# A change to a kernel

A Trainium2 kernel in raw Bass. Each change is traced through the code before it is run; then its result is given, and at the end why.

## The inputs

From the reference program:

~~~python
kernel_name = 'mk_gnn_ffn_d1_gnn_r8_648e0a'
~~~

The reference program's inputs, by name, type and shape:

~~~text
x: float32 [6250, 256]
src: int32 [106250]
dst: int32 [106250]
L0_gnn_Wq: float32 [256, 25]
L0_gnn_bq: float32 [25]
L0_gnn_Wk: float32 [256, 25]
L0_gnn_bk: float32 [25]
L0_ffn_gamma: float32 [256]
L0_ffn_beta: float32 [256]
L0_ffn_Wr: float32 [256, 8]
L0_ffn_br: float32 [8]
L0_ffn_W1: float32 [8, 256, 512]
L0_ffn_b1: float32 [8, 512]
L0_ffn_W2: float32 [8, 512, 256]
L0_ffn_b2: float32 [8, 256]
~~~

## The kernel

This version passes the check below. Parts that the changes do not touch are left out, as marked.

~~~python
import concourse.bass as bass
from concourse import mybir
from contextlib import ExitStack
F32 = mybir.dt.float32
BF16 = mybir.dt.bfloat16
I32 = mybir.dt.int32
I16 = mybir.dt.int16
U32 = mybir.dt.uint32
ALU = mybir.AluOpType
ACT = mybir.ActivationFunctionType
X_AXIS = mybir.AxisListType.X
XY_AXIS = mybir.AxisListType.XY
AT_LEAST = "sem-ge"
P = 128
N = 6250
D = 256
S = 25
E_IN = 106250
NE = 8
H = 512
EPS = 1e-5
NT = -(-N // P)
LAST = N - (NT - 1) * P
CH = 7
NCH = NT // CH
CHROWS = CH * P
NULL_T = NT
NTX = NT + 1
PAD_DST = NT * P - 1
G = 4
GE = G * P
NG = -(-E_IN // GE)
GP = NG // 2
FULLP = E_IN // (2 * GE)
RESTE = E_IN - FULLP * 2 * GE
BAND = P // G
ROW = D + 1 + S
W1COLS = D + 1
# ... lines 39 to 44 stand in the diff
BIG = 1e30
DK = 5.0
CAP = 6528
ST = 256
MROW = D + 4
XE_ROWS = NE * CAP
OUT_ROWS = N + ST
def build(nc, x, src, dst, Wq, bq, Wk, bk, gamma, beta, Wr, br, W1, b1, W2, b2, out):
    ctx = ExitStack()
    with ctx:
        def sb(name, shape, dt=F32):
            return ctx.enter_context(nc.sbuf_tensor(name, shape, dt))
        def sem(name):
            return ctx.enter_context(nc.semaphore(name))
        ctx.enter_context(nc.allow_non_contiguous_dma(reason="small columns of weights"))
# ... lines 60 to 66 stand in the diff
        dstcol = sb("dstcol", [P, NG, G])
        ident = sb("ident", [P, P])
        pen = sb("pen", [P, P], BF16)
        tri = sb("tri", [P, P], BF16)
        ones = sb("ones", [P, P])
        ones_b = sb("ones_b", [P, P], BF16)
        iota8 = sb("iota8", [P, NE])
        ecap = sb("ecap", [P, NE])
        tok = sb("tok", [P, NT])
        itemidx = sb("itemidx", [P, ICOLS])
# ... lines 77 to 83 stand in the diff
        brb = sb("brb", [P, NE])
        wrg = sb("wrg", [P, 2, NE])
        lbias = sb("lbias", [P, NE])
        betas = sb("betas", [P, 2, P])
        gcol = sb("gcol", [P, 2])
        bcol = sb("bcol", [P, 2])
# ... lines 90 to 95 stand in the diff
        w2s = arena_b[:, 2048:4096].rearrange("p (e c d) -> p e c d", e=2, c=4)
        b2b = arena_b[:, 4096:6144].rearrange("p (e d) -> p e d", e=NE)
        b1c = arena_b[:, 6144:6144 + 4 * NE]
        xrows = arena_b[:, 6400:6400 + 2 * MROW].rearrange("p (k r) -> p k r", k=2)
        xT = arena_b[:, 7000:7512].rearrange("p (c n) -> p c n", c=2)
        hT = arena_b[:, 7600:8624].rearrange("p (m n) -> p m n", m=4)
# ... lines 102 to 113 stand in the diff
        xnT = arena_a[:, 7300:7300 + 2 * D].rearrange("p (b c n) -> p b c n", b=2, c=2)
        xlT = sb("xlT", [P, 2, 2, P])
        st = sb("st", [P, 2, CH, 6])
        mv = sb("mv", [P, 2, CH, 2])
        lnv = sb("lnv", [P, 2, CH])
        rstd = sb("rstd", [P, 2, CH])
        gmax = sb("gmax", [P, 2])
        gmin = sb("gmin", [P, 2])
        ghl = sb("ghl", [P, 2, 2], I32)
# ... lines 123 to 129 left out
        diag = sb("diag", [P, 4, GP])
# ... lines 131 to 162 left out
        cnt_i = sb("cnt_i", [1, NE], I32)
        nst_i = sb("nst_i", [1, NE], I32)
# ... lines 165 to 167 left out
        eend = sb("eend", [1, NE + 1], I32)
# ... lines 169 to 171 left out
        wtok = sb("wtok", [P, 2])
        tokB = sb("tokB", [P, 2], I32)
        b1e = sb("b1e", [P, 4])
        ps = ctx.enter_context(nc.psum_tensor("pb", [P, 8 * 512], F32))
        pb = [ps[:, i * 512:(i + 1) * 512] for i in range(8)]
# ... lines 177 to 192 stand in the diff
        s_qs = sem("s_qs"); s_qt = sem("s_qt"); s_qTs = sem("s_qTs"); s_kts = sem("s_kts"); s_mask = sem("s_mask")
        s_sc = sem("s_sc"); s_mx = sem("s_mx"); s_mn = sem("s_mn"); s_nb = sem("s_nb"); s_md = sem("s_md")
        s_ms = sem("s_ms"); s_p = sem("s_p"); s_al = sem("s_al"); s_pt = sem("s_pt"); s_pts = sem("s_pts")
        s_pv = sem("s_pv"); s_acc = sem("s_acc")
        tk_v = sem("tk_v"); tk_a = sem("tk_a"); tk_p = sem("tk_p"); tk_g = sem("tk_g"); tk_s = sem("tk_s")
        a_x = [sem(f"a_x{i}") for i in range(2)]
        a_o = [sem(f"a_o{i}") for i in range(2)]
        a_v = sem("a_v"); a_wr = sem("a_wr"); a_lb = sem("a_lb"); a_x2 = sem("a_x2"); a_rl = sem("a_rl")
        a_st = sem("a_st"); a_mv = sem("a_mv"); a_ln = sem("a_ln"); a_rs = sem("a_rs")
        a_xn = sem("a_xn"); a_tp = sem("a_tp"); a_ev = sem("a_ev"); a_lg = sem("a_lg"); a_df = sem("a_df")
        a_ex = sem("a_ex"); a_as = sem("a_as"); a_pos = sem("a_pos"); a_slot = sem("a_slot")
        a_sc = [sem(f"a_sc{i}") for i in range(2)]
        a_cnt = sem("a_cnt"); a_tail = sem("a_tail")
        b_w = [sem(f"b_w{i}") for i in range(2)]
        b_c = sem("b_c"); b_v = sem("b_v"); b_rl = sem("b_rl"); b_eq = sem("b_eq"); b_ws = sem("b_ws")
        b_tl = sem("b_tl"); b_tok = sem("b_tok"); b_b1 = sem("b_b1"); b_xt = sem("b_xt"); b_xe = sem("b_xe")
        b_h = sem("b_h"); b_g = sem("b_g"); b_y = sem("b_y"); b_meta = sem("b_meta")
        b_ys = sem("b_ys"); b_yb = sem("b_yb"); b_sc = [sem(f"b_sc{i}") for i in range(2)]
# ... lines 211 to 230 left out
        def last_quad(eng):
            return eng.value_load(incl_i[0:1, NG + 1:NG + 2], min_val=NG // 4 - 1, max_val=NG * NT // 4)
        def counter(eng, k):
            known = {}
            def number(j):
                if j not in known:
                    known[j] = 4 * k + j if isinstance(k, int) else eng.to_reg(k * 4 + j)
                return known[j]
            return number
        def expert_ends(eng, e):
            lo = eng.value_load(eend[0:1, bass.ds(e, 1)], min_val=0, max_val=NE * 25)
            hi = eng.value_load(eend[0:1, bass.ds(e + 1, 1)], min_val=1, max_val=NE * 25)
            return lo, hi
        def x_tiles(ap, lo, n):
# ... lines 245 to 276 stand in the diff
                sp.sem_inc(xg_free, 1)
                sp.dma_start(idx[:, (v + AHEAD) % ISLOTS, :], srccol[:, bass.ds(g + AHEAD, 1), :].rearrange("p o g -> p (o g)"))\
                    .then_inc(s_idx[(v + AHEAD) % ISLOTS], 16)
            def load_x(c, b, last=False):
                if not last:
                    sp.dma_start(xr[:, b, :, :], x_tiles(x, c * CHROWS, CH)).then_inc(a_x[b], 16)
                else:
                    sp.dma_start(xr[:, b, 0:CH - 1, :], x_tiles(x, c * CHROWS, CH - 1)).then_inc(a_x[b], 16)
                    sp.dma_start(xr[0:LAST, b, CH - 1, :], x[(NT - 1) * P:N, :]).then_inc(a_x[b], 16)
            sp.wait_ge(s_m0, 1)
            load_x(0, 0)
            load_x(1, 1)
            with sp.Fori(0, NG // ISLOTS - 1) as k:
# ... lines 290 to 292 left out
            sp.wait_ge(s_acc, n_items + 2)
# ... lines 294 to 332 left out
            with sp.Fori(0, NE) as e:
                lo, hi = expert_ends(sp, e)
                first = sp.snap(e * CAP - lo * ST)
                with sp.Fori(lo, hi) as i:
# ... lines 337 to 340 left out
                    sp.dma_start(xrows[:, :, :], xe_dram[bass.ds(row, ST), :]
                                 .rearrange("(k p) r -> p k r", p=P)).then_inc(b_rl, 16)
            hi = sp.value_load(eend[0:1, NE:NE + 1], min_val=1, max_val=NE * 25)
            sp.wait_ge(b_xt, hi)
            sp.wait_ge(b_meta, hi)
            sp.sem_inc(tk_s, 1)
            sp.dma_start(xrows[:, :, :], xe_dram[0:ST, :].rearrange("(k p) r -> p k r", p=P)).then_inc(b_rl, 16)
            sp.wait_ge(b_rl, hi * 16 + 16)
            sp.sem_inc(tk_s, 1)
            for k in range(2):
                sp.wait_ge(b_sc[k], hi * 16 + 16)
                sp.sem_inc(tk_s, 1)
        @block.gpsimd
# ... lines 354 to 359 stand in the diff
            cst(g.memset(ones_b[:, :], 1.0))
            cst(g.memset(tri[:, :], 1.0))
            cst(g.memset(vmask[:, :], 1.0))
            cst(g.memset(tail[:, :, :], 0.0))
            g.wait_ge(s_cst, 7)
            g.affine_select(out=ident[:, :], in_=ident[:, :], compare_op=ALU.not_equal, fill=1.0, base=0,
                            pattern=[[-1, P]], channel_multiplier=1).then_inc(s_id, 1)
            g.affine_select(out=pen[:, :], in_=pen[:, :], compare_op=ALU.not_equal, fill=-BIG, base=0,
                            pattern=[[-1, P]], channel_multiplier=1).then_inc(s_id, 1)
            g.affine_select(out=tri[:, :], in_=tri[:, :], compare_op=ALU.is_gt, fill=0.0, base=0,
                            pattern=[[1, P]], channel_multiplier=-1).then_inc(s_id, 1)
            g.affine_select(out=vmask[:, :], in_=vmask[:, :], compare_op=ALU.is_ge, fill=0.0, base=LAST - 1,
                            pattern=[[0, 1]], channel_multiplier=-1).then_inc(s_id, 1)
            g.iota(tail[:, :, D:D + 1], [[P, 2]], base=N, channel_multiplier=1,
                   allow_small_or_imprecise_dtypes=True).then_inc(s_id, 1)
            g.memset(tail[:, :, D + 3:D + 4], -1.0).then_inc(s_id, 1)
            g.iota(itemidx[:, :], [[P, ICOLS]], base=0, channel_multiplier=1,
                   allow_small_or_imprecise_dtypes=True).then_inc(s_id, 1)
            g.iota(iota8[:, :], [[1, NE]], base=0, channel_multiplier=0,
                   allow_small_or_imprecise_dtypes=True).then_inc(s_id, 1)
            g.iota(ecap[:, :], [[CAP, NE]], base=0, channel_multiplier=0,
                   allow_small_or_imprecise_dtypes=True).then_inc(s_id, 1)
            g.iota(tok[:, :], [[P, NT]], base=0, channel_multiplier=1,
                   allow_small_or_imprecise_dtypes=True).then_inc(s_id, 1)
            g.memset(acc[:, NULL_T, :], 0.0).then_inc(s_id, 1)
            g.memset(m_all[:, NULL_T:NTX], 0.0).then_inc(s_id, 1)
            g.iota(iota_p[:, :], [[1, P]], base=0, channel_multiplier=0,
# ... lines 387 to 403 stand in the diff
                slot = v % XSLOTS
                g.wait_ge(s_idx[v], 16 * (k + 1))
                g.wait_ge(xg_free, gr + 1)
                g.sem_inc(tk_g, 1)
                for j in range(G):
                    g.indirect_dma_start(
                        out=xg[:, slot * G + j, :], out_offset=None, in_=rows_dram[:, :],
                        in_offset=bass.IndirectOffsetOnAxis(ap=idx[:, v, j:j + 1], axis=0)).then_inc(s_g[slot], 16)
                if not first:
                    landed = ISLOTS // XSLOTS * k + (v - 1) // XSLOTS + 1
                    g.wait_ge(s_g[(v - 1) % XSLOTS], 16 * G * landed)
# ... lines 415 to 450 left out
            def add_rows(e):
                lo, hi = expert_ends(g, e)
                for k in range(2):
                    g.wait_ge(b_sc[k], lo * 16 + 16)
                    g.sem_inc(tk_g, 1)
                with g.Fori(lo, hi) as i:
                    for k in range(2):
                        g.wait_ge(b_yb, i * 2 + k + 1)
                        g.sem_inc(tk_g, 1)
                        g.indirect_dma_start(
                            out=out[:, :], in_=ybuf[:, k, :], in_offset=None,
                            out_offset=bass.IndirectOffsetOnAxis(ap=tokB[:, k:k + 1], axis=0),
                            compute_op=ALU.add).then_inc(b_sc[k], 16)
            add_rows(0)
            with g.Fori(0, NE // 2 - 1) as k:
                for b in range(2):
                    load_w(2 * k + 2 + b, b)
                    add_rows(2 * k + 1 + b)
# ... lines 469 to 491 stand in the diff
            v.wait_ge(s_rawf, 2)
            dg = rawf[0:GP, 1, :].rearrange("p (h n) -> p h n", h=2)
            v.tensor_reduce(gmin[0:GP, :], dg, axis=X_AXIS, op=ALU.min).then_inc(s_eng0, 1)
            v.tensor_reduce(gmax[0:GP, :], dg, axis=X_AXIS, op=ALU.max).then_inc(s_eng0, 1)
            v.wait_ge(s_eng0, 2)
            v.tensor_copy(ghl[0:GP, 0, :], gmax[0:GP, :]).then_inc(s_eng0, 1)
            v.tensor_copy(ghl[0:GP, 1, :], gmin[0:GP, :]).then_inc(s_eng0, 1)
            v.wait_ge(s_eng0, 4)
            v.tensor_scalar(ghl[0:GP, :, :], ghl[0:GP, :, :], 7, None, ALU.arith_shift_right).then_inc(s_eng0, 1)
            v.wait_ge(s_eng0, 5)
            v.tensor_copy(ghf[0:GP, 1, :], ghl[0:GP, 1, :]).then_inc(s_eng0, 1)
            v.tensor_tensor(ghf[0:GP, 0, :], ghl[0:GP, 0, :], ghl[0:GP, 1, :], ALU.subtract).then_inc(s_eng0, 1)
            v.wait_ge(s_eng0, 7)
            v.tensor_scalar(ghf[0:GP, 0, :], ghf[0:GP, 0, :], 1.0, None, ALU.add).then_inc(s_grp, 1)
            v.wait_ge(s_grp, 1)
            v.wait_ge(s_id, 12)
            for k in range(2):
# ... lines 509 to 562 stand in the diff
            v.tensor_tensor(basef[:, :], incl[:, :], cntb[:, 0, :], ALU.subtract).then_inc(s_eng0, 1)
            v.tensor_copy(incl_i[:, 0:NG], incl[0:1, :]).then_inc(s_eng0, 1)
            for o, more in ((NG, 3), (NG + 2, P + 5)):
                v.tensor_scalar(incl_i[:, o:o + 1], incl[0:1, NG - 1:NG], float(more), None, ALU.add).then_inc(s_ci, 1)
            v.wait_ge(s_ci, 2)
# ... lines 568 to 570 left out
            v.tensor_scalar(incl_i[:, NG + 1:NG + 2], incl_i[:, NG:NG + 1], -1.0, None, ALU.add).then_inc(s_ci, 1)
            v.wait_ge(s_eng0, 10)
            v.tensor_tensor(delta[:, :], cntb[:, 1, :], basef[:, :], ALU.subtract).then_inc(s_eng0, 1)
            v.wait_ge(s_eng0, 11)
            v.tensor_scalar(stepw[:, 0:1], delta[:, 0:1], 1.0, float(TBITS), ALU.mult, ALU.add).then_inc(s_eng0, 1)
            v.tensor_tensor(stepw[:, 1:NG], delta[:, 1:NG], delta[:, 0:NG - 1], ALU.subtract).then_inc(s_eng0, 1)
            v.wait_ge(s_eng0, 13)
            v.tensor_scalar(stepw[:, 1:NG], stepw[:, 1:NG], float(TBITS), None, ALU.add).then_inc(s_eng0, 1)
            v.wait_ge(s_eng0, 14)
# ... lines 580 to 582 left out
            with v.Fori(0, columns) as c:
                free = v.to_reg(c + 1)
                v.scalar_tensor_tensor(out=gsel[:, :], in0=basef[:, :], scalar=col(itemidx, c), in1=stepw[:, :],
                                       op0=ALU.is_le, op1=ALU.mult, accum_out=col(icode, c))\
                    .wait_op(s_gs, free, AT_LEAST).then_inc(s_gs, 1)
            v.wait_ge(s_gs, columns + 1)
            v.sem_inc(tk_v, 1)
            v.tensor_tensor(icode[:, :], icode[:, :], itemidx[:, :], ALU.add).then_inc(s_eng0, 1)
            v.tensor_scalar(ivalid[:, :], itemidx[:, :], incl[:, NG - 1:NG], None, ALU.is_lt).then_inc(s_eng0, 1)
            null = float(NULL_T + TBITS * (NG - 1))
            v.wait_ge(s_eng0, 16)
# ... lines 594 to 614 stand in the diff
                for j in range(G):
                    ins = v.tensor_scalar(mask[:, i % 2, j, :], iota_p[:, :], first_node[:, bass.ds(t, 1)],
# ... lines 617 to 623 stand in the diff
                v.wait_ge(s_sc, done)
                v.tensor_reduce(mx[:, :], score_banks[:, :, :], axis=XY_AXIS, op=ALU.max).then_inc(s_mx, 1)
                v.tensor_tensor(mnew[:, :], m_all[:, bass.ds(tile(i), 1)], mx[:, :], ALU.max)\
                    .wait_op(s_mx, done, AT_LEAST).then_inc(s_mn, 1)
                v.wait_ge(s_mn, done)
                v.tensor_scalar(nbias[:, i % 2:i % 2 + 1], mnew[:, :], -1.0 / DK, None, ALU.mult).then_inc(s_nb, 1)
            def keep_maximum(i, t, before, done):
                m = m_all[:, bass.ds(t, 1)]
                ins = v.tensor_tensor(mdiff[:, i % 2:i % 2 + 1], m, mnew[:, :], ALU.subtract)
                if before is not None:
                    ins.wait_op(s_al, before, AT_LEAST)
                ins.then_inc(s_md, 1)
                v.tensor_tensor(m, m, mnew[:, :], ALU.max).wait_op(s_md, done, AT_LEAST).then_inc(s_ms, 1)
            def quad(k):
                cnt = counter(v, k)
                tile, group, _ = item_reader(v, k)
                for i in range(4):
                    first = isinstance(k, int) and i == 0
# ... lines 642 to 782 left out
            def finish(e, i):
# ... lines 784 to 794 left out
                for k in range(2):
                    ins = v.tensor_tensor(ysum[:, k, :], pb[3 + k][:, 0:D],
                                          b2b[:, bass.ds(e, 1), :].rearrange("p o d -> p (o d)"), ALU.add)
                    if k == 0:
                        ins.wait_op(b_y, one, AT_LEAST)
                    ins.then_inc(b_ys, 1)
                for k in range(2):
# ... lines 802 to 804 left out
                    v.tensor_scalar(ybuf[:, k, :], ysum[:, k, :], wsel[:, k:k + 1], None, ALU.mult).then_inc(b_yb, 1)
            v.wait_ge(a_tail, 16 * (3 + NE + 2 * NE))
            meta(16)
            with v.Fori(0, NE) as e:
                lo, hi = expert_ends(v, e)
                with v.Fori(lo, hi) as i:
                    finish(e, i)
# ... lines 812 to 818 stand in the diff
                         (bqk[:, S:2 * S], bk.partition_broadcast(P)),
                         (wr[:, :, :], Wr.rearrange("(c p) e -> p c e", p=P)),
                         (brb[:, :], br.partition_broadcast(P)),
# ... lines 822 to 871 stand in the diff
                a.wait_ge(xg_ready, ready)
                a.sem_inc(tk_a, 1)
                nc.scalar.copy(qs[:, :, 0:S], xg[:, bass.ds(slot, G), W1COLS:ROW]).then_inc(s_qs, 1)
            def copy_qT(ahead):
                a.wait_ge(s_qt, ahead)
                nc.scalar.copy(qT[:, :], pb[0][:, 0:P]).then_inc(s_qTs, 1)
            def exponentials(i, done):
                a.wait_ge(s_nb, done)
                nc.scalar.activation(prob[:, :].rearrange("p (j n) -> p j n", j=G),
                                     score_banks[:, :, :], ACT.Exp, bias=nbias[:, i % 2:i % 2 + 1],
                                     scale=1.0 / DK).then_inc(s_p, 1)
            def scale_and_copy(i, done):
# ... lines 884 to 887 left out
                nc.scalar.copy(probT[:, i % 2, :], pb[2][:, :]).then_inc(s_pts, 1)
# ... lines 889 to 934 left out
            def xT_copy(ready):
                a.wait_ge(b_xt, ready)
                for h in range(2):
                    nc.scalar.activation(xT[:, h, :], pb[0][:, h * ST:(h + 1) * ST], ACT.Identity,
                                         bias=bcol[:, h:h + 1], scale=gcol[:, h:h + 1]).then_inc(b_xe, 1)
            xT_copy(1)
            with a.Fori(0, NE) as e:
                lo, hi = expert_ends(a, e)
                a.wait_ge(b_g, lo * 4)
                a.sem_inc(tk_a, 1)
                nc.scalar.copy(b1e[:, :], b1c[:, bass.ds(e * 4, 4)]).then_inc(b_b1, 1)
                a.wait_ge(b_b1, e + 1)
                a.sem_inc(tk_a, 1)
                with a.Fori(lo, hi) as i:
                    rows_ready = [a.to_reg(i * 4 + m + 1) for m in range(4)]
                    ready = a.to_reg(i + 2)
                    for m in range(4):
                        a.wait_ge(b_h, rows_ready[m])
                        nc.scalar.activation(hT[:, m, :], hidden_bank[m][:, 0:ST], ACT.Gelu,
                                             bias=b1e[:, m:m + 1]).then_inc(b_g, 1)
                    xT_copy(ready)
        @block.tensor
# ... lines 957 to 964 stand in the diff
                for k in range(2):
                    for j in range(G):
                        last = nc.tensor.transpose(pb[6 + k][:, j * GP:(j + 1) * GP],
                                                   rawf[0:GP, k, (h * G + j) * P:(h * G + j + 1) * P], ident[0:GP, 0:GP])
# ... lines 969 to 1016 stand in the diff
            def scores(i, done, taken=None):
                pe.wait_ge(s_mask, done)
                if taken is not None:
                    pe.wait_ge(s_p, taken)
                for j in range(G):
                    mm(score_banks[:, j, :], mask[:, i % 2, j, :], pen[:, :], start=True, stop=False)
                pe.wait_ge(s_kts, done)
                pe.wait_ge(s_qTs, done)
                for j in range(G):
                    band = slice(j * BAND, j * BAND + S)
                    last = mm(score_banks[:, j, :], kts[band, :], qT[band, :], start=False, stop=True)
# ... lines 1028 to 1043 left out
            def quad(k):
                cnt = counter(pe, k)
                _, _, slot = item_reader(pe, k)
                for i in range(4):
                    first = isinstance(k, int) and i == 0
                    scores(i + 1, cnt(i + 2), cnt(i + 1))
                    if not first:
                        before, made = slot(i - 1), cnt(i)
# ... lines 1052 to 1112 left out
            def expert(e, b, k):
                lo, hi = expert_ends(pe, e)
                pe.wait_ge(b_w[b], 32 * (k + 1))
                pe.sem_inc(tk_p, 1)
                with pe.Fori(lo, hi) as i:
# ... lines 1118 to 1121 left out
                    for m in range(4):
                        for c in range(2):
                            last = mm(hidden_bank[m][:, 0:ST],
                                      w1s[:, b, c, m * P:(m + 1) * P], xT[:, c, :], start=c == 0, stop=c == 1,
                                      skip_group_check=True)
# ... lines 1127 to 1155 left out
~~~

## The check

Each version is built for the chip and then run in the instruction-level simulator with its race detector on. The run must end, and the outputs must be finite and agree with the reference within bounds. A version can fail by a data race, a semaphore race, a deadlock, NaN or inf, wrong values, a read of memory that it has not written, or a refusal by the build. The simulator fills memory that was never written with NaN and refuses most reads of bytes that still belong to an earlier tile.

## Change 1, to the kernel above

~~~diff
--- before.py
+++ after.py
@@ -39,6 +39,7 @@
 XSLOTS = 8
 ISLOTS = 8
 AHEAD = 8
+ITEMS_AFTER = 4
 ICOLS = 80
 ITEMS = P * ICOLS
 TBITS = 64
@@ -60,7 +61,7 @@
         rows_dram = nc.dram_tensor("rows_dram", (NT * P, ROW), F32, kind="Internal").ap()
         item_dram = nc.dram_tensor("item_dram", (ITEMS,), I16, kind="Internal").ap()
         xe_dram = nc.dram_tensor("xe_dram", (XE_ROWS, MROW), F32, kind="Internal").ap()
-        acc = sb("acc", [P, NTX, W1COLS])
+        acc = sb("acc", [P, NTX, ROW])
         m_all = sb("m_all", [P, NTX])
         item_row = sb("item_row", [1, ITEMS], I16)
         srccol = sb("srccol", [P, NG, G], I32)
@@ -77,7 +78,6 @@
         vmask = sb("vmask", [P, 1])
         tail = sb("tail", [P, 2, MROW])
         wqk = sb("wqk", [P, 2, 2 * S])
-        wk4 = sb("wk4", [P, 2, G, BAND])
         bqk = sb("bqk", [P, 2 * S])
         bkcol = sb("bkcol", [P, 1])
         wr = sb("wr", [P, 2, NE])
@@ -90,6 +90,8 @@
         epsc = sb("epsc", [P, 2])
         arena_b = sb("arena_b", [P, 9816])
         kT = arena_b[:, 0:NTX * P]
+        k4 = arena_b[:, NTX * P:NTX * P + 2 * CH * P].rearrange("p (b u j s) -> p b u j s", b=2, u=CH, j=G)
+        krow = arena_b[:, 8200:8200 + NT * S].rearrange("p (t s) -> p t s", t=NT)
         iota_p = sb("iota_p", [P, P])
         first_node = sb("first_node", [P, NTX])
         w1s = arena_b[:, 0:2048].rearrange("p (e c h) -> p e c h", e=2, c=2)
@@ -102,12 +104,9 @@
         ybuf = arena_b[:, 8700:9212].rearrange("p (k d) -> p k d", k=2)
         ysum = arena_b[:, 9300:9812].rearrange("p (k d) -> p k d", k=2)
         arena_a = sb("arena_a", [P, 12750])
-        xlr = arena_a[:, 0:2 * CH * W1COLS].rearrange("p (b u d) -> p b u d", b=2, u=CH)
-        prod = arena_a[:, 3600:3600 + NT * S].rearrange("p (t s) -> p t s", t=NT)
-        qk_all = arena_a[:, 4900:4900 + NT * 2 * S].rearrange("p (t s) -> p t s", t=NT)
-        q_all = arena_a[:, 7400:7400 + NT * S].rearrange("p (t s) -> p t s", t=NT)
-        rawf = arena_a[:, 8650:8650 + 2048].rearrange("p (k n) -> p k n", k=2)
-        raw_i = arena_a[:, 10700:10700 + 2048].bitcast(I32).rearrange("p (k n) -> p k n", k=2)
+        qz = arena_a[:, 0:NT * S].rearrange("p (t s) -> p t s", t=NT)
+        rawf = arena_a[:, 1300:1300 + 2048].rearrange("p (k n) -> p k n", k=2)
+        raw_i = arena_a[:, 3400:3400 + 2048].bitcast(I32).rearrange("p (k n) -> p k n", k=2)
         xg = arena_a[:, 0:XSLOTS * G * ROW].rearrange("p (n r) -> p n r", r=ROW)
         xr = arena_a[:, 9100:9100 + 2 * CH * D].rearrange("p (b u d) -> p b u d", b=2, u=CH)
         rows = arena_a[:, 3600:3600 + 2 * CH * MROW].rearrange("p (b u r) -> p b u r", b=2, u=CH)
@@ -177,16 +176,16 @@
         score_banks = ps[:, 4 * 512:8 * 512].rearrange("p (j n) -> p j n", j=G)[:, :, 0:P]
         sums_bank = [pb[3], pb[1]]
         hidden_bank = [pb[1], pb[2], pb[5], pb[6]]
-        s_cst = sem("s_cst"); s_zero = sem("s_zero"); s_wl = sem("s_wl"); s_x = sem("s_x")
-        s_xf = [sem(f"s_xf{i}") for i in range(2)]; s_edge = sem("s_edge")
+        s_cst = sem("s_cst"); s_zero = sem("s_zero"); s_wl = sem("s_wl")
+        s_x = [sem(f"s_x{i}") for i in range(NCH)]; s_edge = sem("s_edge")
         s_id = sem("s_id"); s_iota = sem("s_iota"); s_grpd = sem("s_grpd"); s_gs = sem("s_gs")
         s_ci = sem("s_ci"); s_rawf = sem("s_rawf"); s_et = sem("s_et"); s_ec = sem("s_ec")
         s_eng0 = sem("s_eng0")
         s_v0 = sem("s_v0"); s_grp = sem("s_grp"); s_grpb = sem("s_grpb"); s_iw = sem("s_iw"); s_ir = sem("s_ir")
         s_st = sem("s_st"); s_mv = sem("s_mv"); s_ln = sem("s_ln"); s_rs = sem("s_rs"); s_xl = sem("s_xl")
-        s_accw = sem("s_accw"); s_tp = sem("s_tp"); s_ev = sem("s_ev"); s_qk = sem("s_qk"); s_kt = sem("s_kt")
+        s_tp = sem("s_tp"); s_kr = sem("s_kr"); s_kb = sem("s_kb"); s_k4 = sem("s_k4"); s_e2 = sem("s_e2"); s_t1 = sem("s_t1"); s_t2 = sem("s_t2"); s_ev = sem("s_ev"); s_qk = sem("s_qk"); s_kt = sem("s_kt")
         s_qks = sem("s_qks"); s_q = sem("s_q"); s_m0 = sem("s_m0"); s_rw = sem("s_rw"); s_code = sem("s_code")
-        s_it = sem("s_it"); s_wz = sem("s_wz")
+        s_it = sem("s_it")
         s_idx = [sem(f"s_idx{i}") for i in range(ISLOTS)]
         s_g = [sem(f"s_g{i}") for i in range(XSLOTS)]
         xg_free = sem("xg_free"); xg_ready = sem("xg_ready")
@@ -245,32 +244,28 @@
             return ap[bass.ds(lo, n * P), :].rearrange("(t p) d -> p t d", p=P)
         @block.sync
         def _(sp):
+            for c in range(NCH - 1):
+                sp.dma_start(acc[:, c * CH:(c + 1) * CH, 0:D], x_tiles(x, c * CHROWS, CH)).then_inc(s_x[c], 16)
             sp.wait_ge(s_zero, 3)
-            for k, e in enumerate((src, dst)):
-                sp.dma_start(raw_i[0:FULLP, k, :],
-                             e[0:FULLP * 2 * GE].rearrange("(p n) -> p n", p=FULLP)).then_inc(s_edge, 16)
-                sp.dma_start(raw_i[FULLP:FULLP + 1, k, 0:RESTE],
-                             e[FULLP * 2 * GE:E_IN].rearrange("(p n) -> p n", p=1)).then_inc(s_edge, 16)
-            for c in range(NCH - 1):
-                sp.dma_start(acc[:, c * CH:(c + 1) * CH, 0:D], x_tiles(x, c * CHROWS, CH)).then_inc(s_xf[c] if c < 2 else s_x, 16)
-            sp.dma_start(acc[:, NT - CH:NT - 1, 0:D], x_tiles(x, (NT - CH) * P, CH - 1)).then_inc(s_x, 16)
-            sp.dma_start(acc[0:LAST, NT - 1, 0:D], x[(NT - 1) * P:N, :]).then_inc(s_x, 16)
+            sp.dma_start(acc[:, NT - CH:NT - 1, 0:D], x_tiles(x, (NT - CH) * P, CH - 1)).then_inc(s_x[NCH - 1], 16)
+            for lo, hi in ((0, 96), (96, LAST)):
+                sp.dma_start(acc[lo:hi, NT - 1, 0:D], x[(NT - 1) * P + lo:(NT - 1) * P + hi, :]).then_inc(s_x[NCH - 1], 16)
+            def store_rows(c):
+                sp.wait_ge(s_q, c + 1)
+                sp.dma_start(x_tiles(rows_dram, c * CHROWS, CH), acc[:, c * CH:(c + 1) * CH, :]).then_inc(s_rw, 16)
+            for c in range(2):
+                store_rows(c)
             sp.wait_ge(s_ec, 4)
             for v in range(AHEAD):
                 sp.dma_start(idx[:, v, :], srccol[:, v, :]).then_inc(s_idx[v], 16)
-            with sp.Fori(0, NCH - 1) as c:
-                sp.wait_ge(s_accw, c + 3)
-                sp.dma_start(rows_dram[bass.ds(c * CHROWS, CHROWS), 0:W1COLS].rearrange("(t p) d -> p t d", p=P),
-                             acc[:, bass.ds(c * CH, CH), :]).then_inc(s_rw, 16)
+            for c in range(2, ITEMS_AFTER):
+                store_rows(c)
             sp.wait_ge(s_code, 1)
             sp.dma_start(item_dram.rearrange("(c p) -> c p", p=P), ilist[:, :]).then_inc(s_iw, 16)
             sp.wait_ge(s_iw, 16)
             sp.dma_start(item_row[:, :], item_dram.rearrange("(o n) -> o n", o=1)).then_inc(s_ir, 16)
-            sp.wait_ge(s_accw, 2 + NCH)
-            sp.dma_start(rows_dram[(NT - CH) * P:NT * P, 0:W1COLS].rearrange("(t p) d -> p t d", p=P),
-                         acc[:, NT - CH:NT, :]).then_inc(s_rw, 16)
-            sp.wait_ge(s_q, 1)
-            sp.dma_start(rows_dram[:, W1COLS:ROW].rearrange("(t p) s -> p t s", p=P), q_all[:, :, :]).then_inc(s_rw, 16)
+            for c in range(ITEMS_AFTER, NCH):
+                store_rows(c)
             def give_back(g, v):
                 done = sp.value_load(incl_i[0:1, bass.ds(g, 1)], min_val=1, max_val=NG * NT)
                 sp.wait_ge(s_pv, done)
@@ -354,6 +349,12 @@
         def _(g):
             def cst(ins):
                 ins.then_inc(s_cst, 1)
+            g.wait_ge(s_zero, 3)
+            for k, e in enumerate((src, dst)):
+                g.dma_start(raw_i[0:FULLP, k, :],
+                            e[0:FULLP * 2 * GE].rearrange("(p n) -> p n", p=FULLP)).then_inc(s_edge, 16)
+                g.dma_start(raw_i[FULLP:FULLP + 1, k, 0:RESTE],
+                            e[FULLP * 2 * GE:E_IN].rearrange("(p n) -> p n", p=1)).then_inc(s_edge, 16)
             cst(g.memset(ident[:, :], 0.0))
             cst(g.memset(pen[:, :], 0.0))
             cst(g.memset(ones[:, :], 1.0))
@@ -387,17 +388,7 @@
                    allow_small_or_imprecise_dtypes=True).then_inc(s_iota, 1)
             g.iota(first_node[:, :], [[P, NTX]], base=0, channel_multiplier=0,
                    allow_small_or_imprecise_dtypes=True).then_inc(s_iota, 1)
-            g.sem_inc(s_accw, 2)
-            def keep(c, b):
-                g.wait_ge(s_xl, CH * (c + 1))
-                g.sem_inc(tk_g, 1)
-                g.tensor_copy(acc[:, bass.ds(c * CH, CH), :], xlr[:, b, :, :]).then_inc(s_accw, 1)
-            with g.Fori(0, NCH // 2) as k:
-                for b in range(2):
-                    keep(2 * k + b, b)
-            keep(NCH - 1, 0)
-            g.wait_ge(s_rw, 16 * (NCH + 1))
-            g.wait_ge(s_m0, 1)
+            g.wait_ge(s_rw, 16 * NCH)
             g.sem_inc(xg_free, XSLOTS)
             def gather(k, v, first=False):
                 gr = k * ISLOTS + v
@@ -469,23 +460,53 @@
             add_rows(NE - 1)
         @block.vector
         def _(v):
-            v.memset(acc[96:P, NT - 1, 0:D], 0.0).then_inc(s_zero, 1)
             v.memset(raw_i[96:P, 0, :], 0).then_inc(s_zero, 1)
             v.memset(raw_i[96:P, 1, :], PAD_DST).then_inc(s_zero, 1)
+            v.memset(acc[96:P, NT - 1, 0:D], 0.0).then_inc(s_zero, 1)
+            v.memset(acc[:, 0:NT, D:W1COLS], 1.0).then_inc(s_v0, 1)
+            v.memset(k4[:, :, :, :, S:BAND], 0.0).then_inc(s_v0, 1)
+            v.memset(bkcol[:, :], 0.0).then_inc(s_v0, 1)
             v.memset(qs[:, :, :], 0.0).then_inc(s_v0, 1)
-            v.memset(xlr[:, :, :, D:W1COLS], 1.0).then_inc(s_v0, 1)
             v.memset(epsc[:, 0:1], EPS).then_inc(s_v0, 1)
             v.memset(epsc[:, 1:2], EPS * EPS).then_inc(s_v0, 1)
             v.memset(zero8[:, :], 0.0).then_inc(s_v0, 1)
             v.memset(asg[:, :, :], 0.0).then_inc(s_v0, 1)
             v.memset(eend[:, :], 0).then_inc(s_v0, 1)
-            v.sem_inc(s_qks, 2)
-            v.sem_inc(s_acc, 2)
             v.memset(stepw[:, :], 0.0).then_inc(s_v0, 1)
             v.memset(icode[:, :], 0.0).then_inc(s_v0, 1)
-            v.memset(wk4[:, :, :, :], 0.0).then_inc(s_wz, 1)
-            v.memset(bkcol[:, :], 0.0).then_inc(s_wz, 1)
-            v.memset(kT[:, NT * P:NTX * P], 0.0).then_inc(s_wz, 1)
+            v.memset(kT[:, NT * P:NTX * P], 0.0).then_inc(s_v0, 1)
+            v.sem_inc(s_acc, 2)
+            def statistics_0(c):
+                v.wait_ge(s_x[c], 48 if c == NCH - 1 else 16)
+                for u in range(CH):
+                    v.bn_stats(st[:, c % 2, u, :], acc[:, c * CH + u, 0:D]).then_inc(s_st, 1)
+                v.wait_ge(s_st, CH * (c + 1))
+                for u in range(CH):
+                    v.bn_aggr(mv[:, c % 2, u, :], st[:, c % 2, u, :]).then_inc(s_mv, 1)
+                v.wait_ge(s_mv, CH * (c + 1))
+            def normalise_0(c):
+                v.wait_ge(s_rs, c + 1)
+                for u in range(CH):
+                    t = c * CH + u
+                    v.tensor_scalar(acc[:, t, 0:D], acc[:, t, 0:D], mv[:, c % 2, u, 0:1], rstd[:, c % 2, u:u + 1],
+                                    ALU.subtract, ALU.mult).then_inc(s_xl, 1)
+            def add_biases(c):
+                made = pb[2 + c % 2][:, 0:CH * 2 * S].rearrange("p (u s) -> p u s", u=CH)
+                v.wait_ge(s_qk, CH * (c + 1))
+                v.tensor_tensor(qz[:, c * CH:(c + 1) * CH, :], made[:, :, 0:S],
+                                bqk[:, 0:S].unsqueeze(1).to_broadcast([P, CH, S]), ALU.add).then_inc(s_qks, 1)
+                v.tensor_tensor(krow[:, c * CH:(c + 1) * CH, :], made[:, :, S:2 * S],
+                                bqk[:, S:2 * S].unsqueeze(1).to_broadcast([P, CH, S]), ALU.add).then_inc(s_kr, 1)
+            def tanh_0(c):
+                z = qz[:, c * CH:(c + 1) * CH, :]
+                v.wait_ge(s_e2, c + 1)
+                v.tensor_scalar(z, z, BIG, 1.0, ALU.min, ALU.add).then_inc(s_t1, 1)
+                v.wait_ge(s_t1, c + 1)
+                v.reciprocal(z, z).then_inc(s_t2, 1)
+                v.wait_ge(s_t2, c + 1)
+                v.tensor_scalar(acc[:, c * CH:(c + 1) * CH, W1COLS:ROW], z, -2.0, 1.0, ALU.mult, ALU.add).then_inc(s_q, 1)
+            statistics_0(0)
+            normalise_0(0)
             v.wait_ge(s_edge, 64)
             for k in range(2):
                 v.tensor_copy(rawf[0:GP, k, :], raw_i[0:GP, k, :]).then_inc(s_rawf, 1)
@@ -509,54 +530,21 @@
                 for h in range(2):
                     v.tensor_scalar(diag[0:GP, 2 * k + h, :], ident[0:GP, 0:GP], ghf[0:GP, k, h:h + 1], None, ALU.mult)\
                         .then_inc(s_grpd, 1)
-            v.wait_ge(s_zero, 3)
-            def node_tile(t):
-                return acc[:, bass.ds(t, 1), 0:D].rearrange("p o d -> p (o d)")
-            def statistics_0(c, b):
-                for u in range(CH):
-                    v.bn_stats(st[:, b, u, :], node_tile(c * CH + u)).then_inc(s_st, 1)
-                v.wait_ge(s_st, CH * (c + 1))
-                v.sem_inc(tk_v, 1)
-                for u in range(CH):
-                    v.bn_aggr(mv[:, b, u, :], st[:, b, u, :]).then_inc(s_mv, 1)
-            def normalise_0(c, b):
-                v.wait_ge(s_tp, CH * (c + 1))
-                v.sem_inc(tk_v, 1)
-                v.wait_ge(s_accw, c + 1)
-                v.sem_inc(tk_v, 1)
-                v.wait_ge(s_rs, c + 1)
-                v.sem_inc(tk_v, 1)
-                for u in range(CH):
-                    v.tensor_scalar(xlr[:, b, u, 0:D], node_tile(c * CH + u), mv[:, b, u, 0:1], rstd[:, b, u:u + 1],
-                                    ALU.subtract, ALU.mult).then_inc(s_xl, 1)
-            def add_biases(c, b):
-                made = CH * c + CH if isinstance(c, int) else v.to_reg(c * CH + CH)
-                v.tensor_tensor(qk_all[:, bass.ds(c * CH, CH), :],
-                                pb[2 + b][:, 0:CH * 2 * S].rearrange("p (u s) -> p u s", u=CH),
-                                bqk[:, :].unsqueeze(1).to_broadcast([P, CH, 2 * S]), ALU.add)\
-                    .wait_op(s_qk, made, AT_LEAST).then_inc(s_qks, 1)
-            v.wait_ge(s_xf[0], 16)
-            statistics_0(0, 0)
-            v.wait_ge(s_xf[1], 16)
-            statistics_0(1, 1)
-            normalise_0(0, 0)
+            statistics_0(1)
+            normalise_0(1)
             v.wait_ge(s_grpb, 1)
-            v.wait_ge(s_v0, 9)
+            v.wait_ge(s_v0, 12)
             for k in range(2):
                 v.tensor_copy(cntb[:, k, :].rearrange("p (q h) -> p h q", h=2),
-                              pb[3][:, k * 2 * GP:(k + 1) * 2 * GP].rearrange("p (h q) -> p h q", h=2)).then_inc(s_grpd, 1)
-            v.wait_ge(s_wl, 16 * 16)
-            with v.Fori(0, NCH // 2 - 1) as k:
-                for b in range(2):
-                    c = 2 * k + b
-                    normalise_0(c + 1, 1 - b)
-                    v.wait_ge(s_x, 16 * (NCH - 1))
-                    v.sem_inc(tk_v, 1)
-                    statistics_0(c + 2, b)
-                    add_biases(c, b)
-            normalise_0(NCH - 2, 1)
-            statistics_0(NCH - 1, 0)
-            add_biases(NCH - 3, 0)
+                              pb[5][:, k * 2 * GP:(k + 1) * 2 * GP].rearrange("p (h q) -> p h q", h=2)).then_inc(s_grpd, 1)
+            v.wait_ge(s_wl, 16 * 12)
+            statistics_0(2)
+            add_biases(0)
+            normalise_0(2)
+            statistics_0(3)
+            tanh_0(0)
+            add_biases(1)
+            normalise_0(3)
             v.wait_ge(s_grpd, 6)
             v.tensor_tensor_scan(incl[:, :], cntb[:, 0, :], stepw[:, :], 0.0, ALU.add, ALU.add).then_inc(s_eng0, 1)
             v.wait_ge(s_eng0, 8)
@@ -594,21 +582,29 @@
             v.tensor_scalar(icode[:, :], icode[:, :], -float(TBITS) - null, None, ALU.add).then_inc(s_eng0, 1)
             v.wait_ge(s_eng0, 17)
             v.tensor_tensor(icode[:, :], icode[:, :], ivalid[:, :], ALU.mult).then_inc(s_eng0, 1)
-            normalise_0(NCH - 1, 0)
-            add_biases(NCH - 2, 1)
+            statistics_0(4)
+            tanh_0(1)
+            add_biases(2)
+            normalise_0(4)
             v.wait_ge(s_it, 1)
             v.tensor_scalar(ilist[:, :], pb[6][0:ICOLS, 0:P], null, None, ALU.add).then_inc(s_code, 1)
-            add_biases(NCH - 1, 0)
-            v.wait_ge(s_q, 1)
-            v.wait_ge(s_qks, 2 + NCH)
-            v.tensor_tensor(prod[:, :, :], q_all[:, :, :], qk_all[:, :, S:2 * S], ALU.mult).then_inc(s_eng0, 1)
+            for c in range(5, NCH):
+                statistics_0(c)
+                tanh_0(c - 3)
+                add_biases(c - 2)
+                normalise_0(c)
+            add_biases(NCH - 2)
+            tanh_0(NCH - 3)
+            add_biases(NCH - 1)
+            tanh_0(NCH - 2)
+            tanh_0(NCH - 1)
+            v.wait_ge(s_kr, NCH)
+            v.wait_ge(s_q, NCH)
+            v.tensor_tensor(krow[:, :, :], krow[:, :, :], acc[:, 0:NT, W1COLS:ROW], ALU.mult).then_inc(s_eng0, 1)
             v.wait_ge(s_eng0, 19)
-            v.wait_ge(s_accw, 2 + NCH)
-            v.wait_ge(s_kt, 2 + 2 * NCH)
             v.wait_ge(s_ir, 16)
             v.wait_ge(s_iota, 2)
-            v.wait_ge(s_id, 12)
-            v.tensor_reduce(m_all[:, 0:NT], prod[:, :, :], axis=X_AXIS, op=ALU.add).then_inc(s_m0, 1)
+            v.tensor_reduce(m_all[:, 0:NT], krow[:, :, :], axis=X_AXIS, op=ALU.add).then_inc(s_m0, 1)
             v.wait_ge(s_m0, 1)
             def edge_mask(i, t, gr):
                 node = dstcol[:, bass.ds(gr, 1), :].rearrange("p o j -> p (o j)")
@@ -617,7 +613,7 @@
                                           node[:, j:j + 1], ALU.add, ALU.not_equal)
                 ins.then_inc(s_mask, 1)
             def add_sums(i, t, done):
-                a = acc[:, bass.ds(t, 1), :].rearrange("p o d -> p (o d)")
+                a = acc[:, bass.ds(t, 1), 0:W1COLS].rearrange("p o d -> p (o d)")
                 v.scalar_tensor_tensor(out=a, in0=a, scalar=alpha[:, i % 2:i % 2 + 1], in1=sums_bank[i % 2][:, 0:W1COLS],
                                        op0=ALU.mult, op1=ALU.add).wait_op(s_pv, done, AT_LEAST).then_inc(s_acc, 1)
             def maximum(i, tile, done):
@@ -812,7 +808,6 @@
         @block.scalar
         def _(a):
             a.preload_act_table_set("natural_log_exp_and_others")
-            a.sem_inc(s_kt, 2)
             for o, i in ((wqk[:, :, 0:S], Wq.rearrange("(c p) s -> p c s", p=P)),
                          (wqk[:, :, S:2 * S], Wk.rearrange("(c p) s -> p c s", p=P)),
                          (bqk[:, 0:S], bq.partition_broadcast(P)),
@@ -822,50 +817,61 @@
                          (gcol[:, :], gamma.rearrange("(c p) -> p c", p=P)),
                          (bcol[:, :], beta.rearrange("(c p) -> p c", p=P))):
                 a.dma_start(o, i).then_inc(s_wl, 16)
-            a.wait_ge(s_wz, 3)
+            a.wait_ge(s_v0, 12)
             for j in range(G):
-                a.dma_start(wk4[:, :, j, 0:S], Wk.rearrange("(c p) s -> p c s", p=P)).then_inc(s_wl, 16)
                 a.dma_start(bkcol[j * BAND:j * BAND + S, :], bk.rearrange("(s o) -> s o", o=1)).then_inc(s_wl, 16)
-            a.wait_ge(s_wl, 16 * 16)
-            a.wait_ge(s_v0, 9)
-            def inverse_std(c, b):
+            a.wait_ge(s_wl, 16 * 12)
+            def inverse_std(c):
                 a.wait_ge(s_mv, CH * (c + 1))
-                nc.scalar.activation(lnv[:, b, :], mv[:, b, :, 1], ACT.Ln, bias=epsc[:, 0:1]).then_inc(s_ln, 1)
+                nc.scalar.activation(lnv[:, c % 2, :], mv[:, c % 2, :, 1], ACT.Ln, bias=epsc[:, 0:1]).then_inc(s_ln, 1)
                 a.wait_ge(s_ln, c + 1)
-                nc.scalar.activation(rstd[:, b, :], lnv[:, b, :], ACT.Exp, scale=-0.5).then_inc(s_rs, 1)
-            def copy_keys(c, lo, n, bank):
-                a.wait_ge(s_qk, CH * c + lo + n)
-                a.sem_inc(tk_a, 1)
-                nc.scalar.activation(kT[:, bass.ds((c * CH + lo) * P, n * P)], bank[:, 0:n * P], ACT.Identity,
-                                     bias=bkcol[:, :]).then_inc(s_kt, 1)
-            def chunk_0(c, b, first=False, last=False):
-                for u in range(CH):
-                    a.wait_ge(s_tp, 2 * CH + c * CH + u + 1)
-                    nc.scalar.copy(xlT[:, (7 * b + u) % 2, :, :].rearrange("p c n -> p (c n)"),
-                                   pb[(7 * b + u) % 2][:, 0:D]).then_inc(s_ev, 1)
-                    if u == 1 and not first:
-                        copy_keys(c - 1, 4, CH - 4, pb[5])
-                    if u == 1 and not last:
-                        inverse_std(c + 1, 1 - b)
-                    if u == CH - 2:
-                        copy_keys(c, 0, 4, pb[4])
+                nc.scalar.activation(rstd[:, c % 2, :], lnv[:, c % 2, :], ACT.Exp, scale=-0.5).then_inc(s_rs, 1)
+            def exp_0(c):
+                z = qz[:, c * CH:(c + 1) * CH, :]
+                a.wait_ge(s_qks, c + 1)
+                nc.scalar.activation(z, z, ACT.Exp, scale=2.0).then_inc(s_e2, 1)
+            def bands_0(c):
+                a.wait_ge(s_kr, c + 1)
+                if c >= 2:
+                    a.wait_ge(s_kb, CH * (c - 1))
+                nc.scalar.copy(k4[:, c % 2, :, :, 0:S],
+                               pb[2 + c % 2][:, 0:CH * 2 * S].rearrange("p (u s) -> p u s", u=CH)[:, :, S:2 * S]
+                               .unsqueeze(2).to_broadcast([P, CH, G, S])).then_inc(s_k4, 1)
+            def copy_keys(c):
+                for o, n, bank in ((0, 4, pb[4]), (4, CH - 4, pb[5])):
+                    a.wait_ge(s_kb, CH * c + o + n)
+                    nc.scalar.activation(kT[:, (c * CH + o) * P:(c * CH + o + n) * P], bank[:, 0:n * P], ACT.Identity,
+                                         bias=bkcol[:, :]).then_inc(s_kt, 1)
+            def chunk_0(c):
+                for u in range(CH):
+                    t = c * CH + u
+                    a.wait_ge(s_tp, t + 1)
+                    if t >= 2:
+                        a.wait_ge(s_qk, t - 1)
+                    nc.scalar.copy(xlT[:, t % 2, :, :].rearrange("p c n -> p (c n)"), pb[t % 2][:, 0:D]).then_inc(s_ev, 1)
+                    if u == 0 and c + 1 < NCH:
+                        inverse_std(c + 1)
+                    if u == 1 and c >= 1:
+                        bands_0(c - 1)
+                    if u == 3 and c >= 1:
+                        exp_0(c - 1)
+                    if u == 5 and c >= 2:
+                        copy_keys(c - 2)
+            inverse_std(0)
+            chunk_0(0)
             for h in range(2):
                 for k, o in ((0, srccol), (1, dstcol)):
                     a.wait_ge(s_et, 2 * h + k + 1)
                     nc.scalar.copy(o[:, h:NG:2, :].rearrange("p q j -> p j q"),
                                    pb[6 + k][:, 0:G * GP].rearrange("p (j q) -> p j q", j=G)).then_inc(s_ec, 1)
-            inverse_std(0, 0)
-            chunk_0(0, 0, first=True)
-            with a.Fori(0, NCH // 2 - 1) as k:
-                for b in (1, 0):
-                    chunk_0(2 * k + 2 - b, b)
-            chunk_0(NCH - 2, 1)
-            chunk_0(NCH - 1, 0, last=True)
-            copy_keys(NCH - 1, 4, CH - 4, pb[5])
-            a.wait_ge(s_qks, 2 + NCH)
-            nc.scalar.activation(q_all[:, :, :], qk_all[:, :, 0:S], ACT.Tanh).then_inc(s_q, 1)
+            for c in range(1, NCH):
+                chunk_0(c)
+            bands_0(NCH - 1)
+            exp_0(NCH - 1)
+            copy_keys(NCH - 2)
+            copy_keys(NCH - 1)
             a.wait_ge(s_m0, 1)
-            a.wait_ge(s_kt, 2 + 2 * NCH)
+            a.wait_ge(s_kt, 2 * NCH)
             def copy_k(t):
                 nc.scalar.copy(kts[:, :], kT[:, bass.ds(t * P, P)]).then_inc(s_kts, 1)
             def copy_q(ready, slot):
@@ -957,8 +963,40 @@
         def _(pe):
             mm = nc.tensor.matmul
             pe.wait_ge(s_id, 12)
+            def transposes_0(t):
+                pe.wait_ge(s_xl, t + 1)
+                if t >= 2:
+                    pe.wait_ge(s_ev, t - 1)
+                for h in range(2):
+                    last = nc.tensor.transpose(pb[t % 2][:, h * P:(h + 1) * P], acc[:, t, h * P:(h + 1) * P], ident[:, :])
+                last.then_inc(s_tp, 1)
+            def products_0(t):
+                c, u = t // CH, t % CH
+                if u == 0 and c >= 2:
+                    pe.wait_ge(s_qks, c - 1)
+                    pe.wait_ge(s_kr, c - 1)
+                    pe.wait_ge(s_k4, c - 1)
+                pe.wait_ge(s_ev, t + 1)
+                for h in range(2):
+                    last = mm(pb[2 + c % 2][:, u * 2 * S:(u + 1) * 2 * S], xlT[:, t % 2, h, :], wqk[:, h, :],
+                              start=h == 0, stop=h == 1, skip_group_check=True)
+                last.then_inc(s_qk, 1)
+            def keys_0(c):
+                pe.wait_ge(s_k4, c + 1)
+                if c:
+                    pe.wait_ge(s_kt, 2 * c)
+                for u in range(CH):
+                    bank = pb[4][:, u * P:(u + 1) * P] if u < 4 else pb[5][:, (u - 4) * P:(u - 3) * P]
+                    nc.tensor.transpose(bank, k4[:, c % 2, u, :, :].rearrange("p j s -> p (j s)"), ident[:, :])                        .then_inc(s_kb, 1)
+            def chunk_0(c):
+                transposes_0(c * CH)
+                for u in range(CH):
+                    if u + 1 < CH:
+                        transposes_0(c * CH + u + 1)
+                    products_0(c * CH + u)
+            pe.wait_ge(s_wl, 16 * 12)
+            chunk_0(0)
             pe.wait_ge(s_rawf, 2)
-            pe.sem_inc(s_tp, 2 * CH)
             for h in range(2):
                 if h:
                     pe.wait_ge(s_ec, 2)
@@ -969,48 +1007,23 @@
                     last.then_inc(s_et, 1)
             pe.wait_ge(s_grpd, 4)
             for k in range(4):
-                last = mm(pb[3][:, k * GP:(k + 1) * GP], ones[0:GP, :], diag[0:GP, k, :], start=True, stop=True,
+                last = mm(pb[5][:, k * GP:(k + 1) * GP], ones[0:GP, :], diag[0:GP, k, :], start=True, stop=True,
                           skip_group_check=True)
             last.then_inc(s_grpb, 1)
-            pe.wait_ge(s_wl, 16 * 16)
-            def transposes_0(c, b, u):
-                pe.wait_ge(s_xl, c * CH + u + 1)
-                for h in range(2):
-                    last = nc.tensor.transpose(pb[(7 * b + u) % 2][:, h * P:(h + 1) * P], xlr[:, b, u, h * P:(h + 1) * P],
-                                               ident[:, :])
-                last.then_inc(s_tp, 1)
-            def products_0(c, b, u):
-                w = (7 * b + u) % 2
-                keys = pb[4][:, u * P:(u + 1) * P] if u < 4 else pb[5][:, (u - 4) * P:(u - 3) * P]
-                pe.wait_ge(s_ev, c * CH + u + 1)
-                for h in range(2):
-                    mm(pb[2 + b][:, u * 2 * S:(u + 1) * 2 * S], xlT[:, w, h, :], wqk[:, h, :], start=h == 0, stop=h == 1,
-                       skip_group_check=True)
-                for h in range(2):
-                    last = mm(keys, wk4[:, h, :, :].rearrange("p j s -> p (j s)"), xlT[:, w, h, :], start=h == 0, stop=h == 1,
-                              skip_group_check=True)
-                last.then_inc(s_qk, 1)
-            def chunk_0(c, b):
-                transposes_0(c, b, 0)
-                transposes_0(c, b, 1)
-                pe.wait_ge(s_qks, c + 1)
-                pe.sem_inc(tk_p, 1)
-                pe.wait_ge(s_kt, c * 2 + 1)
-                pe.sem_inc(tk_p, 1)
-                for u in range(CH):
-                    if u == 4:
-                        pe.wait_ge(s_kt, c * 2 + 2)
-                        pe.sem_inc(tk_p, 1)
-                    products_0(c, b, u)
-                    if u + 2 < CH:
-                        transposes_0(c, b, u + 2)
-            with pe.Fori(0, NCH // 2) as k:
-                for b in range(2):
-                    chunk_0(2 * k + b, b)
+            for c in range(1, 4):
+                if c == 2:
+                    pe.wait_ge(s_grpd, 6)
+                if c >= 2:
+                    keys_0(c - 2)
+                chunk_0(c)
             pe.wait_ge(s_eng0, 18)
             pe.wait_ge(s_ec, 4)
             nc.tensor.transpose(pb[6][0:ICOLS, 0:P], icode[:, :], ident[:, :]).then_inc(s_it, 1)
-            chunk_0(NCH - 1, 0)
+            for c in range(4, NCH):
+                keys_0(c - 2)
+                chunk_0(c)
+            for c in range(NCH - 2, NCH):
+                keys_0(c)
             def q_transposes(ahead):
                 pe.wait_ge(s_qs, ahead)
                 nc.tensor.transpose(pb[0][:, 0:P], qs[:, :, :].rearrange("p j s -> p (j s)"), ident[:, :]).then_inc(s_qt, 1)
~~~

### Trace

1. Hunks in order.
 - Constant `ITEMS_AFTER = 4`; `acc` widened from 257 to 282 columns; `wk4` dropped.
 - `k4` and `krow` placed in `arena_b`; `qz`, `rawf` and `raw_i` re-placed in `arena_a`.
 - Semaphores: `s_x` becomes seven; `s_kr, s_kb, s_k4, s_e2, s_t1, s_t2` are new; `s_accw, s_wz, s_xf` go.
 - Sync: x loads first, `store_rows(c)` on `s_q`. Gpsimd: edge loads move here; `keep`, the increments of `s_accw` and the wait on `s_m0` go.
 - Vector: new memsets, unrolled statistics, in-place normalise, tanh from Exp, counts read from `pb[5]`, `krow` product.
 - Scalar: `exp_0`, `bands_0`, `copy_keys`, unrolled chunks. Tensor: transposes from `acc`, keys by transposing `k4`, counts into `pb[5]`.

2. Layout. NT=49, NTX=50, CH=7, NCH=7, ROW=282. In `arena_b`, `kT` ends at 6400, `k4` covers 6400:8192, `krow` 8200:9425, of 9816. In `arena_a`, `qz` is 0:1225, `rawf` 1300:3348, `raw_i` 3400:5448; `xr` starts at 9100. SBUF growth is 5000 bytes for `acc` less 1024 for `wk4`; the total cannot be formed from the printed lines. Nothing live overlaps in this phase except `xg` (0:9024), taken in step 8.

3. Counts. `s_v0`: acc ones, k4, bkcol, qs, two epsc, zero8, asg, eend, stepw, icode, kT make 12, matching `wait_ge(s_v0, 12)`. `s_wl`: the old 16 less four `wk4` loads is 12. LAST=106, so the last chunk loads with three DMAs, 48 on `s_x[6]`. `s_edge` gets 4 × 16 = 64. `s_rw` gets seven stores, `16 * NCH`. Every wait on these shared DMA semaphores asks for the full total, so no partial sum can satisfy one early.

4. Initial writes. Could a load collide with a memset? Gpsimd waits `s_zero` 3 before writing `raw_i`, and sync waits it before the last tile. The unguarded loads of chunks 0 to 5 touch `0:D`, while the ones memset touches column 256 alone: disjoint bytes. Rows 106 to 127 of tile 48 keep the zero memset, so LayerNorm gives 0 times a finite rstd. Row 103 of `raw_i` is padded before its 778 edges land.

5. PSUM, banks 0 to 3. `transposes_0(t)` waits `s_ev, t - 1`, which means the copy of t-2 is complete: t=2 needs 1, t=48 needs 47. The `xlT` slot is protected by scalar's `s_qk, t - 1`. Products of chunk c reuse bank 2+c%2 after `s_qks`, `s_kr` and `s_k4` reach c-1; chunk 2 needs 1 each, chunk 6 needs 5. Do vector and scalar read one bank together? The Trainium skill's PSUM page makes even read against read in one bank and quadrant a collision. `bands_0` waits `s_kr, c + 1`, attached to vector's second and last read of that bank, so they are separated.

6. PSUM, banks 4 to 7. `copy_keys(c)` reads `pb[4]` at `s_kb` 7c+4, when the tensor engine has moved to `pb[5]`, and `pb[5]` at 7c+7. `keys_0(c+1)` waits `s_kt` 2(c+1), both copies done. The counts in `pb[5]` are read by vector with `s_grpd` 5 and 6; tensor waits `s_grpd, 6` before `keys_0(0)`. `pb[6]` waits `s_ec, 4` before the item transpose.
 Vector no longer waits `s_kt` before the masks: can `scores` overwrite `pb[4]`/`pb[5]` while `copy_keys(6)` reads? `scores` waits `s_qTs` inside itself, so the first `q_transposes` must precede it on the tensor queue. That one waits `s_qs`, which scalar raises only after `a.wait_ge(s_kt, 2 * NCH)`. The hazard is closed although the old wait vanished.

7. Deadlock, early trips. `normalise_0(0)` needs scalar's first `inverse_std`, needing `s_mv` 7 and the weights: available. Scalar then stops in chunk 0, u=0, at `s_mv` 14; vector reaches statistics 1 through edges and diag without needing scalar. Scalar finishes chunk 0 and copies the edge transposes; tensor passes `s_ec, 2`, `s_grpd, 4`, and raises `s_grpb`.
 Middle: `normalise_0(3)` needs `inverse_std(3)` in chunk 2, hence transpose 14, hence `keys_0(0)`, hence `s_k4` 1 from scalar chunk 1 after `add_biases(0)`: issued. `normalise_0(4)` needs `s_rs` 5 from chunk 3, whose `keys_0(1)` needs `s_kt` 2 from chunk 2, u=5: issued. `s_it` follows chunk 3 and `s_eng0` 18.
 Last: `add_biases(6)` needs `s_qk` 49; chunk 6 products need counts of 5, all raised. `bands_0(6)` needs `s_kb` 35 from `keys_0(4)`; `keys_0(6)` needs `s_k4` 7 and `s_kt` 12. Sync's stores 2 and 3 need `s_q` 4, which does not depend on `s_code` consumers. No cycle closes.

8. Gather without `s_m0`. Does `xg` hit live `qz` or `rawf`? All seven `s_q` increments precede `s_rw` 112; the scalar Exp reads of `qz` feed these through `s_e2`. Vector's `rawf` and `raw_i` reads finish behind its own waits on `s_rawf` and `s_eng0`. Tensor's `rawf` reads pass through `s_et`, `s_ec` 4, and the `idx` loads that each gather awaits. Attention writes to `acc` come after a gather, so they also follow every row store.

9. Same-engine results. Statistics wait `s_st` and `s_mv`, normalise waits `s_rs`; tanh waits `s_e2`, `s_t1`, `s_t2`; the `krow` product waits `s_kr` 7 and `s_q` 7, then `s_eng0` 19 guards the reduction. Overwriting `rstd[c%2]`: `inverse_std(c)` follows the copy of transpose 7(c-1), so normalise c-2 is past.
 A stored chunk's columns 0:D reach `s_q` through `s_xl`, `s_tp`, `s_ev`, `s_qk`, `s_qks`, `s_e2`.

10. Values and operands. tanh as 1 - 2/(exp(2z)+1) with exp capped is right. `k4` is copied before the bias, and `bkcol` adds it per partition in `copy_keys`; band padding is zero in both. Each biased add has one PSUM input. The band copy has three free dims, with a broadcast source. The `k4` padding memset has four free dims, of which b, u, j form one uniform step of 32. `add_sums` limits itself to `W1COLS`. Uses of `acc` in omitted lines cannot be checked.

11. Weighing. The riskiest access is the scores write over the key banks after vector lost its `s_kt` wait; `s_qs` behind scalar's `s_kt` wait closes it. The counts, the bank turns and all three sampled schedules hold, so the forecast is a pass, with residual doubt over space and the wide memset pattern.

Verdict before the run: it passes the check (chance of passing: 85 in 100).

### Result

The version passed the check. It also gave the right result on a Trainium2 chip.

## Why change 1 passed

A near version failed with a data race:

~~~text
RaceCondition: Single-core race (core 0)
WRITE(acc) without proper synchronization with prior op WRITE(acc) which is DVE instruction #3, but this WRITE is only synchronized with DVE instructions through #1. The current op is SDMA packets on HWDGE queue of SP (qSPDynamicHW) engines 0,1 (#7 on engine 0).
Prior Instruction I-1287 : DVE Memset out=[dt.float32@acc_set+1367136:[[14100, 32], [1, 256]]] mode=Const constant=0  update:S[s_zero]++1
[cut]
~~~

From that version to this one:

~~~diff
--- before.py
+++ after.py
@@ -247,7 +247,8 @@
             for c in range(NCH - 1):
                 sp.dma_start(acc[:, c * CH:(c + 1) * CH, 0:D], x_tiles(x, c * CHROWS, CH)).then_inc(s_x[c], 16)
-            sp.wait_ge(s_zero, 1)
+            sp.wait_ge(s_zero, 3)
             sp.dma_start(acc[:, NT - CH:NT - 1, 0:D], x_tiles(x, (NT - CH) * P, CH - 1)).then_inc(s_x[NCH - 1], 16)
-            sp.dma_start(acc[0:LAST, NT - 1, 0:D], x[(NT - 1) * P:N, :]).then_inc(s_x[NCH - 1], 16)
+            for lo, hi in ((0, 96), (96, LAST)):
+                sp.dma_start(acc[lo:hi, NT - 1, 0:D], x[(NT - 1) * P + lo:(NT - 1) * P + hi, :]).then_inc(s_x[NCH - 1], 16)
             def store_rows(c):
                 sp.wait_ge(s_q, c + 1)
@@ -477,5 +478,5 @@
             v.sem_inc(s_acc, 2)
             def statistics_0(c):
-                v.wait_ge(s_x[c], 32 if c == NCH - 1 else 16)
+                v.wait_ge(s_x[c], 48 if c == NCH - 1 else 16)
                 for u in range(CH):
                     v.bn_stats(st[:, c % 2, u, :], acc[:, c * CH + u, 0:D]).then_inc(s_st, 1)
@@ -1011,15 +1012,15 @@
             last.then_inc(s_grpb, 1)
             for c in range(1, 4):
-                chunk_0(c)
-                if c == 1:
+                if c == 2:
                     pe.wait_ge(s_grpd, 6)
                 if c >= 2:
                     keys_0(c - 2)
+                chunk_0(c)
             pe.wait_ge(s_eng0, 18)
             pe.wait_ge(s_ec, 4)
             nc.tensor.transpose(pb[6][0:ICOLS, 0:P], icode[:, :], ident[:, :]).then_inc(s_it, 1)
             for c in range(4, NCH):
+                keys_0(c - 2)
                 chunk_0(c)
-                keys_0(c - 2)
             for c in range(NCH - 2, NCH):
                 keys_0(c)
~~~

The riskiest place is the ragged tile. `v.memset(acc[96:P, NT - 1, 0:D], 0.0)` and the load of rows `96` to `LAST` both write partitions 96 to 105, so the load must land last. Vector now issues that memset third on `s_zero`, after the two `raw_i` memsets; `sp.wait_ge(s_zero, 3)` is therefore the line that orders it.

The near version had `sp.wait_ge(s_zero, 1)`, which the first `raw_i` memset alone satisfies. The message says so: the earlier write is "DVE instruction #3" on `acc`, while the load is synchronized only "through #1". It does not name the load; engines 0,1 make it likely the 106-partition one, since the Trainium skill's DMA page takes the largest k up to 16 dividing the outer dimension, here 2. Splitting at 96 changes the engine spread, not the order; `48` counts the extra DMA. In the passing kernel the `acc` memset came first and sync waited for 3 before any load.

The near version's order of `keys_0` would also stop (not run). Scalar holds in chunk 2 at `copy_keys(0)`, waiting `s_kb` 4, having raised `s_ev` to 20. Tensor's `products_0(20)` waits for 21, ahead of `keys_0(0)`. Here `keys_0(c - 2)` comes first.

The trace in hindsight. The forecast was right. Step 4 decided the ragged tile: "sync waits it before the last tile". Step 7 closed the chunk order by placing `keys_0(0)` ahead of transpose 14. The doubts of step 11, space and the wide `k4` memset pattern, are settled by the pass and the chip result. Steps 2 and 10 left the space total and uses of `acc` in omitted lines open. Step 6 inferred the place of the first `q_transposes` from the wait in `scores`, because the call is left out.

To carry over. When memsets sharing one semaphore are reordered, recount which increment each waiter needs before its overlapping write. When an in-order engine's chunk calls are reordered, run one chunk against the other engine's waits inside it.
